# A change to a kernel

A Trainium2 kernel in raw Bass. Each change is traced through the code before it is run; then its result is given, and at the end why.

## The inputs

The reference program's inputs, by name, type and shape:

~~~text
x: float32 [2, 1024, 256]
ctx_1024: float32 [2, 77, 256]
mask_Bx1xSxS2_bk1: bool [2, 1, 1024, 77]
mask_Bx1xSxS2_ik1: int32 [2, 1, 1024, 77]
mask_BxSxS2_ik1: int32 [2, 1024, 77]
mask_BxS2_bf1: bool [2, 77]
L0_xattn_Wq: float32 [256, 256]
L0_xattn_bq: float32 [256]
L0_xattn_Wk: float32 [256, 256]
L0_xattn_bk: float32 [256]
L0_xattn_Wv: float32 [256, 256]
L0_xattn_bv: float32 [256]
L0_xattn_Wo: float32 [256, 256]
L0_xattn_bo: float32 [256]
L0_ffn_gate_w: float32 [8, 256]
L0_ffn_gate_b: float32 [8]
L0_ffn_expert_w: float32 [8, 256, 256]
L0_ffn_expert_b: float32 [8, 256]
L1_xattn_wq: float32 [256, 256]
L1_xattn_wk: float32 [256, 256]
L1_xattn_wv: float32 [256, 256]
L1_xattn_wo: float32 [256, 256]
L1_xattn_bo: float32 [256]
L1_ffn_rhs: float32 [256, 256]
L2_xattn_gamma: float32 [256]
L2_xattn_beta: float32 [256]
L2_ffn_gate_weight: float32 [8, 256]
L2_ffn_e_score_correction_bias: float32 [8]
L2_ffn_gate_proj: float32 [8, 128, 256]
L2_ffn_up_proj: float32 [8, 128, 256]
L2_ffn_down_proj: float32 [8, 256, 128]
L3_xattn_Wq: float32 [256, 1024]
L3_xattn_Wk: float32 [256, 256]
L3_xattn_Wv: float32 [256, 256]
L3_xattn_Wo: float32 [1024, 256]
L3_xattn_rel_pos_bias: float32 [16, 768]
L3_ffn_router_w: float32 [256, 8]
L3_ffn_router_b: float32 [8]
L3_ffn_w1: float32 [8, 256, 1024]
L3_ffn_b1: float32 [8, 1024]
L3_ffn_w2: float32 [8, 1024, 256]
L3_ffn_b2: float32 [8, 256]
L3_ffn_ow1: float32 [256, 1024]
L3_ffn_ob1: float32 [1024]
L3_ffn_ow2: float32 [1024, 256]
L3_ffn_ob2: float32 [256]
~~~

## The kernel

This version passes the check below. Parts that the changes do not touch are left out, as marked.

~~~python
import numpy as np
import concourse.bass as bass
from concourse import mybir
from contextlib import ExitStack
F32 = mybir.dt.float32
F32R = mybir.dt.float32r
BF16 = mybir.dt.bfloat16
I32 = mybir.dt.int32
U8 = mybir.dt.uint8
ALU = mybir.AluOpType
ACT = mybir.ActivationFunctionType
AX = mybir.AxisListType
P = 128
NT = 16
TB = 8
D = 256
CL = 77
HC = 8 * CL
QC = 4 * CL
NEG = -float(2 ** 50)
MAGIC = 12582912.0
NJ = 23
CAP = 320
OVER = 2048 - CAP
NS3 = 8 * CAP + OVER
BLK0 = [0, 1, 3, 4, 6]
BLKN = [2, 3, 2, 3, 2]
C_IDX = 0
C_THR = 8
C_TRI = 16
C_END = 80
C_E320 = 264
C_KIND = 272
C_VIND = 276
C_IDX4 = 531
C_ALL = 535
class Lane:
    def __init__(self, sem, clock):
        self.sem, self.n, self.prog, self.seen = sem, 0, [], {}
        self.t, self.at, self.clock = 0.0, 0.0, clock
    def wait(self, *toks):
        for k in toks:
            if k is None:
                continue
            if isinstance(k, list):
                self.wait(*k)
                continue
            sem, v, t = k
            self.at = max(self.at, t)
            if self.seen.get(sem, 0) < v:
                self.seen[sem] = v
                self.prog.append((0, sem, v))
    def put(self, cost, fn, sem, inc):
        start = max(self.t, self.at)
        self.t = start + cost
        self.at = 0.0
        self.prog.append((1, fn, sem, inc))
        self.clock["emitted"] += 1
        self.clock["last"] = self.t
        return self.t
    def quiet(self, cost, fn):
        self.put(cost, fn, None, 0)
    def do(self, cost, fn, late=120.0):
        t = self.put(cost, fn, self.sem, 1)
        self.n += 1
        self.clock["last"] = t + late
        return (self.sem, self.n, t + late)
    def play(self, eng):
        for kind, a, *b in self.prog:
            if kind == 0:
                eng.wait_ge(a, b[0])
            else:
                i = a(eng)
                if b[0] is not None:
                    i.then_inc(b[0], b[1])
class Ring:
    def __init__(self, n):
        self.q = [(i, []) for i in range(n)]
    def get(self):
        while not self.q:
            yield
        return self.q.pop(0)
    def free(self, i, *toks):
        self.q.append((i, list(toks)))
    def after(self, *toks):
        self.q = [(i, t + list(toks)) for i, t in self.q]
def bc(ap, dims):
    return bass.AP(tensor=ap.tensor, offset=ap.offset, ap=[list(ap.ap[0])] + [list(d) for d in dims])
def build_model(nc, I, out, last=8):
    ctx = ExitStack()
    with ctx:
        def sb(name, shape, dt=F32):
            return ctx.enter_context(nc.sbuf_tensor("s_" + name, shape, dt))
        def sem(name):
            return ctx.enter_context(nc.semaphore("q_" + name))
        clock = {"emitted": 0, "last": 0.0}
        PE, AC, DV, PO, SP = (Lane(sem(n), clock) for n in ("pe", "act", "dve", "pool", "sp"))
        ps = ctx.enter_context(nc.psum_tensor("ps", [P, 8, 512], F32))
        X = sb("X", [P, NT, D])
        XN = sb("XN", [P, NT, D])
        XNT = sb("XNT", [P, 2, 2, 512])
        QT = sb("QT", [P, 2, 2, 512])
        PB = sb("PB", [P, 3, 640])
        PT = sb("PT", [P, 2, 640])
        ATT = sb("ATT", [P, 2, D])
        OT = sb("OT", [P, 2, 2, 128])
        R1 = sb("R1", [P, 8600])
        R2 = sb("R2", [P, 6144])
        R3 = sb("R3", [P, 2560])
        R4 = sb("R4", [P, 2048])
        CT = sb("CT", [P, 2, 2, CL])
        CTS = sb("CTS", [P, 2, 2, CL])
        CN = sb("CN", [P, 2, D + 1])
        CST = sb("CST", [P, C_ALL])
        ROPE = sb("ROPE", [P, TB, 2, 64])
        IDN = sb("IDN", [P, P])
        SELF = sb("SELF", [P, 640])
        VAUG = sb("VAUG", [P, 2, 16, 17])
        KT = sb("KT", [P, 2, CL])
        ONE1 = sb("ONE1", [1, P])
        XS = sb("XS", [P, 2, D])
        XST = sb("XST", [P, 2, 2, 128])
        YB = sb("YB", [P, 3, D])
        GA = sb("GA", [P, 4, D])
        HB = sb("HB", [P, 2, 2, 128])
        HT = sb("HT", [P, 2, 128])
        LG = sb("LG", [P, 2, 8, 8])
        RT = sb("RT", [P, 2, 12, 64])
        RV = sb("RV", [P, 2, 24, 8])
        SLOT = sb("SLOT", [P, 2, 2, 8], I32)
        EIDF = sb("EIDF", [P, 2, 24])
        EID = sb("EID", [P, 2, 24], I32)
        ST = sb("ST", [P, 4, 24])
        SM = sb("SM", [P, 4, 32])
        SMI = sb("SMI", [P, 4, 4], I32)
        MX = sb("MX", [P, 4, 8])
        REC = sb("REC", [P, 4, 8])
        ONES = sb("ONES", [33, P], F32R)
        BR = sb("BR", [33, 2816], F32R)
        MKR = sb("MKR", [97, 4096], BF16)
        MK = MKR[0:CL, :].rearrange("p (l n) -> p l n", l=2)
        MROW = MKR[96:97, 0:2 * QC].rearrange("p (b n) -> p b n", b=2)
        ZROW = MKR[96:97, 1024:1160]
        SELB = sb("SELB", [CL, QC], BF16)
        UB = sb("UB", [P, P], BF16)
        OB = sb("OB", [P, P], BF16)
        MB = sb("MB", [P, 2, 84], BF16)
        RSQ = sb("RSQ", [P, 2, 256], BF16)
        RSC = sb("RSC", [P, 256])
        LSC = sb("LSC", [P, 2, 4, 4])
        GB = sb("GB", [P, 32])
        GBET = sb("GBET", [P, 2, D])
        QB = sb("QB", [P, 2])
        KB = sb("KB", [P, 2])
        GW = sb("GW", [P, 3, 2, 8])
        B1 = sb("B1", [P, 9, 8])
        xs_d = [nc.dram_tensor(f"xs{b}", [NJ * P, D], F32, kind="Internal").ap() for b in range(2)]
        ys_d = [nc.dram_tensor(f"ys{b}", [NJ * P, D], F32, kind="Internal").ap() for b in range(2)]
        xs3_d = nc.dram_tensor("xs3", [NS3, D], F32, kind="Internal").ap()
        ys3_d = nc.dram_tensor("ys3", [NS3, D], F32, kind="Internal").ap()
        def cst(col, dims, parts=P):
            return bc(CST[0:parts, col:col + 1], dims)
        T = {}
        counts = {}
        dsem = {}
        def dma(lane, key, o, i, cost=650.0, late=2500.0, **kw):
            if key not in dsem:
                dsem[key] = sem("d_" + key)
            counts[key] = counts.get(key, 0) + 16
            t = lane.put(cost, lambda e: e.dma_start(o, i, **kw), dsem[key], 16)
            return (dsem[key], counts[key], t + late)
        def need(*key):
            key = key if len(key) > 1 else key[0]
            while key not in T:
                yield
            return T[key]
        tok = None
        for g in range(4):
            T["x", 0, g] = dma(SP, f"x{g}", X[:, 4 * g:4 * g + 4, :], I["x"][4 * g:4 * g + 4].rearrange("t p d -> p t d"))
            if g == 0:
                dma(SP, "cst", CST[:, :], I["cst"])
                dma(SP, "cst", IDN[:, :], I["idn"])
                dma(SP, "cst", SELF[0:CL, :], I["sel"])
                dma(SP, "cst", CT[:, 0, :, :], I["ctxT"][0].rearrange("(k p) c -> p k c", p=P))
                dma(SP, "cst", CT[:, 1, :, :], I["ctxT"][1].rearrange("(k p) c -> p k c", p=P))
        W0 = R1[:, 0:2048].rearrange("p (w k n) -> p w k n", w=4, k=2)
        W1 = R1[:, 2048:4096].rearrange("p (w k n) -> p w k n", w=4, k=2)
        KX = [R1[:, 4096 + 2252 * l:4096 + 2252 * l + 1232].rearrange("p (b h n) -> p b h n", b=2, h=2) for l in range(2)]
        VX = [R1[:, 4096 + 2252 * l + 1232:4096 + 2252 * (l + 1)].rearrange("p (b h k n) -> p b h k n", b=2, h=2, k=5) for l in range(2)]
        WQ3 = R1[:, 0:2048].rearrange("p (k n) -> p k n", k=2)
        VWO = R1[:, 2048:7168].rearrange("p (b h k n) -> p b h k n", b=2, h=2, k=5)
        KBD = R1[:, 7168:8400].rearrange("p (b g n) -> p b g n", b=2, g=4)
        EW = R2[:, 0:4096].rearrange("p (k e n) -> p k e n", k=2, e=8)
        GU = R2[:, 0:4096].rearrange("p (k e n) -> p k e n", k=2, e=8)
        DN = R2[:, 4096:6144].rearrange("p (e n) -> p e n", e=8)
        VTF = R3[:, 0:2560].rearrange("p (o h n) -> p o h n", o=2, h=2)
        RB = R3[:, 0:2464].rearrange("p (s n) -> p s n", s=2)
        WO3 = R4[:, 0:2048].rearrange("p (r n) -> p r n", r=8)
        QRT = R4[:, 0:2048].rearrange("p (s n) -> p s n", s=4)
        WK3 = QT[:, 0, 0, :].rearrange("p (k n) -> p k n", k=2)
        WV3 = QT[:, 0, 1, :].rearrange("p (k n) -> p k n", k=2)
        KR = QT[:, 1, :, :]
        for w, n in enumerate(("L0_Wk", "L0_Wv", "L0_Wq", "L0_Wo")):
            T["w0", w] = dma(SP, f"w0{w}", W0[:, w], I[n].rearrange("(k p) n -> p k n", p=P))
        dma(SP, "vec", QB[:, :], I["bq"])
        dma(SP, "vec", KB[:, :], I["bk"])
        BVR = GA[0:1, 0, :]
        dma(SP, "vec", BVR, I["bv"])
        MKI = YB[0:CL, :, :].rearrange("p s d -> p (s d)").bitcast(I32)[:, 0:512]
        MKU = MKI.bitcast(U8)
        dma(SP, "vec", MKI, I["m0T"])
        RAW = GA[0:1, 1:3, :]
        T["vec"] = dma(SP, "vec", RAW, I["bo01"])
        dma(SP, "cst2", UB_F := XS[:, 0, 0:128], I["umat"])
        dma(SP, "cst2", ROPE[:, :, :, :], I["rope"])
        dma(SP, "cst2", GB[:, 0:8], I["gb0"].partition_broadcast(P))
        dma(SP, "cst2", GB[:, 8:16], I["cb2"].partition_broadcast(P))
        dma(SP, "cst2", GB[:, 16:24], I["rb3"].partition_broadcast(P))
        dma(SP, "cst2", GBET[:, 0, :], I["gamma"].partition_broadcast(P))
        dma(SP, "cst2", GBET[:, 1, :], I["beta"].partition_broadcast(P))
        for k, n in enumerate(("gw0", "gw2", "rw3")):
            dma(SP, "cst2", GW[:, k], I[n].rearrange("(k p) e -> p k e", p=P))
        dma(SP, "cst2", B1[:, :, :], I["b1"])
        dma(SP, "cst2", CN[0:CL, 0, 0:D], I["ctx"][0])
        T["cst2"] = dma(SP, "cst2", CN[0:CL, 1, 0:D], I["ctx"][1])
        T["cst"] = (dsem["cst"], counts["cst"], 6000.0)
        sco = Ring(2)
        gen = Ring(4)
        rXNT, rQT, rPB, rPT, rATT, rOT = Ring(2), Ring(2), Ring(3), Ring(2), Ring(2), Ring(2)
        rST, rMX, rREC = Ring(4), Ring(4), Ring(4)
        rXS, rXST, rYB, rHB, rHT = Ring(2), Ring(2), Ring(3), Ring(2), Ring(2)
        def bank(g, cols=512, parts=P, off=0):
            return ps[0:parts, 4 + g, off:off + cols]
        def mm(o, l, r, start, stop, n, dt="f", mark=False, tp=None):
            cost = {"f": max(4 * n / 2.4, 107.0), "r": max(n / 2.4, 107.0), "b": max(n / 2.4, 30.0)}[dt]
            f = lambda e: e.matmul(o, l, r, start=start, stop=stop)
            if mark:
                return PE.do(cost, f, late=230.0)
            PE.quiet(cost, f)
        def tr(o, i, parts=P, mark=False):
            f = lambda e: e.transpose(o, i, IDN[0:parts, 0:parts])
            if mark:
                return PE.do(56.0, f, late=230.0)
            PE.quiet(56.0, f)
        def act(o, i, fn, n, **kw):
            return AC.do(60 + 93 * len(kw) + n / 1.2, lambda e: e.activation(o, i, fn, **kw))
        def tt(o, a, b_, op, n):
            return DV.do(65 + n / 0.96, lambda e: e.tensor_tensor(o, a, b_, op=op))
        def ts(o, a, s1, s2, op0, op1, n):
            return DV.do(65 + n / 0.96, lambda e: e.tensor_scalar(o, a, s1, s2, op0=op0, op1=op1)) if op1 is not None else \
                DV.do(65 + n / 0.96, lambda e: e.tensor_scalar(o, a, s1, None, op0=op0))
        def stt(o, a, s, b_, op0, op1, n):
            return DV.do(65 + n / 0.96, lambda e: e.scalar_tensor_tensor(o, a, s, b_, op0=op0, op1=op1))
        def red(o, a, op, n, negate=False):
            return DV.do(65 + n / 0.96, lambda e: e.tensor_reduce(o, a, axis=AX.X, op=op, negate=negate))
        def vcopy(o, a, n):
            return DV.do(65 + n / 0.96, lambda e: e.tensor_copy(o, a))
        def recip(o, a, n):
            return DV.do(65 + 6.4 * n, lambda e: e.reciprocal(o, a))
        def pts(o, a, s1, s2, op0, op1, n):
            return PO.do(200 + n / 1.2, lambda e: e.tensor_scalar(o, a, s1, s2, op0=op0, op1=op1))
        def ptt(o, a, b_, op, n):
            return PO.do(150 + 2.5 * n / 1.2, lambda e: e.tensor_tensor(o, a, b_, op=op))
        def consts():
            Z = XST[:, :, :, :].rearrange("p a b c -> p (a b c)")
            z = DV.do(300, lambda e: e.memset(Z, 0.0))
            SP.wait(z)
            for k, (d, n) in enumerate(((xs_d[0], NJ * 2 * P), (xs_d[1], NJ * 2 * P), (xs3_d, NS3 * 2))):
                full = n // 2 // P * 2 * P
                T["zero", k] = dma(SP, f"z{k}", d[0:full // 2, :].rearrange("(p r) d -> p (r d)", p=P), bc(Z[:, 0:1], [[0, full // 2 // P], [1, 256]]))
                if full < n:
                    T["zero", k] = dma(SP, f"z{k}", d[full // 2:, :], Z[0:(n - full) // 2, 0:256])
            rXST.after(T["zero", 0], T["zero", 1], T["zero", 2])
            yield
            DV.wait(T["cst"])
            DV.do(100, lambda e: e.memset(PB[:, :, HC:640], 0.0))
            DV.do(100, lambda e: e.memset(CN[0:CL, :, D:D + 1], 1.0))
            DV.do(100, lambda e: e.memset(VAUG[0:CL, :, :, 16:17], 1.0))
            T["sel"] = vcopy(SELB[:, :], SELF[0:CL, 0:QC], QC)
            DV.do(100, lambda e: e.memset(ONE1[:, :], 1.0))
            DV.do(100, lambda e: e.memset(ZROW, 0.0))
            DV.do(100, lambda e: e.memset(MB[:, :, :], 0.0))
            DV.do(100, lambda e: e.memset(OB[:, :], 1.0))
            DV.do(100, lambda e: e.memset(BR[:, :].bitcast(F32), 0.0))
            ONF = HB[0:33, 0, 0, :]
            o = DV.do(100, lambda e: e.memset(ONF, 1.0))
            DV.wait(o)
            o = vcopy(ONES[:, :], ONF, P)
            rHB.after(o)
            yield
            DV.wait(T["vec"])
            T["mk", 0] = ts(MK[:, 0, :], MKU, NEG, None, ALU.mult, None, 2048)
            rYB.after(T["mk", 0])
            h = vcopy(BR[0:1, 2304:2816], RAW, 512)
            DV.wait(h, o)
            T["br", 0] = tt(BR[32:33, 2304:2816], RAW.rearrange("p s d -> p (s d)"), BR[0:1, 2304:2816].bitcast(F32), ALU.subtract, 512)
            yield
            DV.wait(T["cst2"])
            T["cst2b"] = vcopy(UB[:, :], UB_F, P)
            rXS.after(T["cst2b"])
            T["cts"] = ts(CTS[:, :, :, :], CT[:, :, :, :], 1.0 / 16, None, ALU.mult, None, 308)
            yield
        def ln4(src, toks, dst, wfree):
            s, fr = yield from rST.get()
            DV.wait(fr, toks)
            sm = SM[:, s]
            for i in range(4):
                a = DV.do(335, lambda e, i=i: e.bn_stats(ST[:, s, 6 * i:6 * i + 6], src[:, i, :]))
            yield
            DV.wait(a)
# ... lines 311 to 316 left out
            v1 = ts(ve, var, 0.0, 1e-5, ALU.max, ALU.add, 4)
            PO.wait(v1)
            pts(nm, mean, -1.0, 0.0, ALU.mult, ALU.add, 4)
            w = pts(h, ve, -0.5, 0.0, ALU.mult, ALU.add, 4)
# ... lines 321 to 326 left out
            yield
            PO.wait(k, w)
            for _ in range(3):
                k = ptt(a_, y, y, ALU.mult, 4)
                PO.wait(k)
                k = ptt(b_, a_, h, ALU.mult, 4)
                PO.wait(k)
                k = pts(a_, b_, 1.5, 1.0, ALU.add, ALU.mult, 4)
                PO.wait(k)
                k = ptt(y, y, a_, ALU.mult, 4)
                PO.wait(k)
                yield
            PO.wait(wfree)
            for i in range(4):
                k = pts(dst[:, i, :], src[:, i, :], nm[:, i:i + 1], y[:, i:i + 1], ALU.add, ALU.mult, 660)
# ... lines 342 to 345 left out
        def xn_chunk(b, c, layer):
            t0 = 8 * b + 4 * c
            toks = []
            if layer == 0:
                toks.append((yield from need("x", 0, 2 * b + c)))
            else:
                for t in range(t0, t0 + 4):
                    toks.append((yield from need("x", layer, t)))
            k = yield from ln4(X[:, t0:t0 + 4, :], toks, XN[:, t0:t0 + 4, :], xfree.get((b, c), []))
            T["xn", layer, b, c] = k
            return k
        def xn_turn(b, c, k):
# ... lines 358 to 360 left out
            for i in range(2):
                g, gf = yield from gen.get()
                PE.wait(gf, k)
                for j in range(2):
                    for h in range(2):
                        p = tr(bank(g, 128, off=128 * (2 * j + h)), XN[:, t0 + 2 * i + j, 128 * h:128 * h + 128], mark=(j + h == 2))
                AC.wait(fr, p)
                o = XNT[:, s, :, 256 * i:256 * i + 256].rearrange("p h (j n) -> p j h n", j=2)
                done.append(act(o, bank(g).rearrange("p (j h n) -> p j h n", j=2, h=2), ACT.Copy, 512))
# ... lines 370 to 373 left out
        WA = [W0, W1]
        def kv01(l, b):
            yield from need("sel")
            w = WA[l]
            for h in range(2):
                g, gf = yield from gen.get()
                PE.wait(gf, T["cst"], (yield from need(f"w{l}", 0)))
                for k in range(2):
                    p = mm(bank(g, CL), w[:, 0, k, 128 * h:128 * h + 128], CT[:, b, k, :], k == 0, k == 1, CL, mark=k == 1)
                kt = KT[:, b, :]
                DV.wait(p, T.get(("kt", b)), T["vec"])
                if l == 0:
                    a = ts(kt, bank(g, CL), KB[:, h:h + 1], None, ALU.add, None, CL)
                else:
                    a = vcopy(kt, bank(g, CL), CL)
                gen.free(g, a)
                DV.wait(a, T["cst"])
                a = tt(KX[l][:, b, h, :].rearrange("p (j c) -> p j c", j=4), bc(kt, [[0, 4], [1, CL]]), cst(C_KIND, [[1, 4], [0, CL]]), ALU.mult, QC)
                T["kt", b] = a
                T["kx", l, b, h] = a
                yield
            g, gf = yield from gen.get()
            PE.wait(gf, (yield from need(f"w{l}", 1)), T["vec"])
            for k in range(2):
                p = mm(bank(g, D, CL), CT[:, b, k, :], w[:, 1, k, :], k == 0, k == 1 and l == 1, D, mark=k == 1)
            if l == 0:
                p = mm(bank(g, D, CL), ONE1[0:1, 0:CL], BVR, False, True, D, mark=True)
            AC.wait(p, T.get(("va", b)), T["sel"])
            a = act(VAUG[0:CL, b, :, 0:16], bank(g, D, CL).rearrange("p (h d) -> p h d", h=16), ACT.Copy, D)
            gen.free(g, a)
            yield
            for h in range(2):
                g, gf = yield from gen.get()
                PE.wait(gf, a)
                for j in range(5):
                    n = 17 * BLKN[j]
                    h0 = 8 * h + BLK0[j]
                    r = VAUG[0:CL, b, h0:h0 + BLKN[j], :].rearrange("p h d -> p (h d)")
                    p = mm(bank(g, n, off=51 * j), SELF[0:CL, 128 * j:128 * j + 128], r, True, True, n, mark=j == 4)
                for j in range(5):
                    n = 17 * BLKN[j]
# ... lines 415 to 421 left out
        def lnq01(l, b, c):
# ... lines 423 to 428 left out
            for h in range(2):
                g, gf = yield from gen.get()
                PE.wait(gf, done, (yield from need(f"w{l}", 2)))
                for k in range(2):
                    p = mm(bank(g), w[:, 2, k, 128 * h:128 * h + 128], XNT[:, s, k, :], k == 0, k == 1, 512, mark=k == 1)
                AC.wait(p, fr)
                if l == 0:
                    AC.wait(T["vec"])
                    a.append(act(QT[:, q, h, :], bank(g), ACT.Identity, 512, bias=QB[:, h:h + 1]))
                else:
# ... lines 439 to 444 left out
        def softmax(sl, mask):
# ... lines 446 to 455 left out
            yield
            AC.wait(a)
            a = act(PB[:, e, 0:HC], PB[:, e, 0:HC], ACT.Exp, HC)
            yield
            return e, a
        def turn(e, tok):
            u, uf = yield from rPT.get()
            g, gf = yield from gen.get()
            PE.wait(gf, tok)
            for j in range(4):
                p = tr(bank(g, 128, off=128 * j), PB[:, e, 128 * j:128 * j + 128], mark=j == 3)
            AC.wait(uf, p)
            a1 = act(PT[:, u, 0:512], bank(g), ACT.Copy, 512)
            gen.free(g, a1)
# ... lines 470 to 520 left out
        def tail01(l, t):
# ... lines 522 to 529 left out
            rATT.free(o, p)
            AC.wait(p, uf)
            a = act(OT[:, u, :, :].rearrange("p k n -> p (k n)"), bank(g, 256), ACT.Copy, 256)
            gen.free(g, a)
# ... lines 534 to 547 left out
            yield
        def first_max(v, oh, tmp, m, n, idx, tok, g=8):
            DV.wait(tok)
            a = red(m, v, ALU.max, g * n)
            DV.wait(a)
# ... lines 553 to 566 left out
        def RV_SCR(m, g):
            return bass.AP(tensor=m.tensor, offset=m.offset + 8, ap=[list(m.ap[0]), [1, g]])
        def r8(b, k):
            return RT[:, b, k, :].rearrange("p (t e) -> p t e", e=8)
        def logits(b, layer, wi, bias):
            outs = []
            for c in range(2):
                k = yield from xn_chunk(b, c, layer)
                s, done, pt = yield from xn_turn(b, c, k)
                g, gf = yield from gen.get()
                PE.wait(gf, done, T["cst2"])
                for i in range(4):
                    for k in range(2):
                        p = mm(bank(g, 8, off=8 * i), XNT[:, s, k, 128 * i:128 * i + 128], GW[:, wi, k, :], k == 0, k == 1, 8, mark=i + k == 4)
                rXNT.free(s, p)
                xfree[b, c] = pt
                DV.wait(p, T.get(("lgfree", b)), T["cst2"])
                o = LG[:, b, 4 * c:4 * c + 4, :]
                src = bank(g, 32).rearrange("p (t e) -> p t e", e=8)
                if bias is None:
                    a = vcopy(o, src, 32)
                else:
                    a = tt(o, src, bc(GB[:, bias:bias + 1], [[0, 4], [1, 8]]), ALU.add, 32)
                gen.free(g, a)
                outs.append(a)
                yield
            return outs
        def dispatch(b, layer, oh1, oh2, tok):
            DV.wait(tok, T.get(("mbfree", b)))
            a = tt(MB[:, b, 0:64], RT[:, b, oh1, :], RT[:, b, oh2, :], ALU.add, 64)
            yield
# ... lines 598 to 636 left out
            yield
            sl = vcopy(SLOT[:, b, :, :], sf, 16)
            t3 = XST_E(b)
            a = tt(t3, bc(end[0:1, :], [[0, NJ], [1, 8]]), cst(C_END, [[8, NJ], [1, 8]], 1), ALU.is_le, NJ * 8)
            DV.wait(a)
            yield
# ... lines 643 to 646 left out
            yield
            PO.wait(sl, T["zero", b], T.get(("xsfree", b)), T["xn", layer, b, 0], T["xn", layer, b, 1])
            sc = []
            for t in range(8):
                for k in range(2):
                    sc = scatter(b, xs_d[b], XN[:, 8 * b + t, :], SLOT[:, b, k, t:t + 1])
                yield
            T["xs", layer, b] = sc
            for c in range(2):
                xfree[b, c] = xfree[b, c] + [sc]
        def XST_E(b):
            return RT[0:1, b, 2:5, :].rearrange("p k n -> p (k n)")[:, 0:8 * NJ].rearrange("p (j e) -> p j e", e=8)
        def scatter(b, dst, src, idx):
            key = f"sc{b}"
            if key not in dsem:
                dsem[key] = sem("d_" + key)
            counts[key] = counts.get(key, 0) + 16
            t = PO.put(1040, lambda e: e.indirect_dma_start(out=dst[:, :], out_offset=bass.IndirectOffsetOnAxis(ap=idx, axis=0), in_=src, in_offset=None), dsem[key], 16)
            return (dsem[key], counts[key], t + 2500)
        def gather(key, src, dst, idx):
            if key not in dsem:
                dsem[key] = sem("d_" + key)
            counts[key] = counts.get(key, 0) + 16
            t = PO.put(1040, lambda e: e.indirect_dma_start(out=dst, out_offset=None, in_=src[:, :], in_offset=bass.IndirectOffsetOnAxis(ap=idx, axis=0)), dsem[key], 16)
            return (dsem[key], counts[key], t + 2500)
        def route0(b):
            lg = yield from logits(b, 1, 0, 0)
            l8 = LG[:, b]
            rv = lambda k: RV[:, b, k, :]
            a = yield from first_max(l8, r8(b, 0), r8(b, 8), rv(0), 8, C_IDX, lg)
            DV.wait(a)
            a = stt(r8(b, 2), r8(b, 0), -1e30, l8, ALU.mult, ALU.add, 64)
            yield
            a = yield from first_max(r8(b, 2), r8(b, 1), r8(b, 8), rv(2), 8, C_IDX, a)
            T["lgfree", b] = a
            d = tt(rv(4), rv(2), rv(0), ALU.subtract, 8)
            AC.wait(d)
            e = act(rv(5), rv(4), ACT.Exp, 8)
            yield
            DV.wait(e)
            s = ts(rv(4), rv(5), 1.0, None, ALU.add, None, 8)
            DV.wait(s)
            s = recip(rv(6), rv(4), 8)
            DV.wait(s)
            s = tt(rv(7), rv(5), rv(6), ALU.mult, 8)
            T["gate", 1, b] = s
            yield from dispatch(b, 1, 0, 1, a)
        def route2(b):
            lg = yield from logits(b, 5, 1, None)
            l8 = LG[:, b]
            rv = lambda k: RV[:, b, k, :]
            AC.wait(lg)
            a = act(r8(b, 0), l8, ACT.Exp, 64, scale=-1.0)
            T["lgfree", b] = a
# ... lines 701 to 750 left out
        def expert(layer, b, j):
# ... lines 752 to 765 left out
            rXS.free(s, p)
            AC.wait(p, uf)
            a = act(XST[:, u, :, :].rearrange("p k n -> p (k n)"), bank(g, 256), ACT.Copy, 256)
            gen.free(g, a)
# ... lines 770 to 786 left out
            else:
# ... lines 788 to 795 left out
                yield
                AC.wait(p, hf)
                a = act(HB[:, hb, 0, :], bank(g, 128), ACT.Tanh, 128, scale=0.5)
                yield
# ... lines 800 to 809 left out
                rHB.free(hb, p)
                AC.wait(p, tf)
                a = act(HT[:, ht, :], bank(g, 128), ACT.Copy, 128)
                gen.free(g, a)
# ... lines 814 to 823 left out
            if j % 2:
                AC.wait(p, yf)
                a = act(YB[:, y, :], bank(g, D), ACT.Copy, D)
            else:
# ... lines 828 to 836 left out
        EWF = R2[:, :]
        def load_eid(e, b, j):
            if "r" not in regs:
                regs["r"] = e.alloc_register("eidr")
            i = e.reg_load(regs["r"], EID[0:1, b, j:j + 1])
            regs["v"] = e.snap(regs["r"], min_val=0, max_val=7)
            return i
        def combine(layer, b, t):
# ... lines 845 to 849 left out
            s, sf = yield from rGA.get()
            PO.wait(sf, ys)
            for k in range(2):
                gs.append((2 * s + k, gather(f"ga{s}{k}", ys_d[b], GA[:, 2 * s + k, :], SLOT[:, b, k, t:t + 1])))
# ... lines 854 to 867 left out
        def rhs_quant():
# ... lines 869 to 886 left out
            for k in range(2):
                g, gf = yield from gen.get()
                PE.wait(gf, a, T["cst"])
                for h in range(2):
                    p = tr(bank(g, 128, off=128 * h), raw[:, h, 128 * k:128 * k + 128], mark=h == 1)
                AC.wait(p)
                c = act(RSQ[:, k, :], bank(g, 256), ACT.Copy, 256)
                gen.free(g, c)
# ... lines 895 to 902 left out
            for h in range(2):
                p = mm(bank(g, 128, off=128 * h), onf, raw[:, h, 0:128], True, True, 128, mark=h == 1)
            AC.wait(p)
            T["rhs"] = [act(RSC[:, :], bank(g, 256), ACT.Copy, 256), c]
            gen.free(g, T["rhs"][0])
# ... lines 908 to 910 left out
        QTB = sb("QTB", [P, 2, 2, 128], BF16)
        rQTB = Ring(2)
        def quant(b, c):
# ... lines 914 to 940 left out
            for i in range(4):
# ... lines 942 to 946 left out
                pts_.append(p)
                AC.wait(p, uf)
                q = act(QTB[:, u, :, :].rearrange("p k n -> p (k n)"), bank(g, 256), ACT.Copy, 256)
                gen.free(g, q)
# ... lines 951 to 969 left out
        def att2(b, c):
# ... lines 971 to 986 left out
            yield
            AC.wait(a, ef)
            for i in range(4):
                x = act(PB[:, e, CL * i:CL * i + CL], bank(g, CL, off=CL * i), ACT.Exp, CL, bias=MX[:, m, i:i + 1])
# ... lines 991 to 998 left out
            rPB.free(e, p)
            AC.wait(p, uf)
            a = act(PT[0:CL, u, 0:512], bank(g, 512, CL), ACT.Copy, 512)
            gen.free(g, a)
            yield
            O = XN[:, t0:t0 + 4, :]
# ... lines 1005 to 1017 left out
            for i in range(4):
                PO.wait(T["x", 4, t0 + i], T["cst2"])
                z = ptt(X[:, t0 + i, :], X[:, t0 + i, :], GBET[:, 1, :], ALU.add, 256)
            k = yield from ln4(O, [v], O, [])
# ... lines 1022 to 1036 left out
        def prep3():
# ... lines 1038 to 1059 left out
            for b in range(2):
# ... lines 1061 to 1085 left out
                T["krfree"] = [a, p]
                AC.wait(p, z1)
                yield
                v = bank(g, QC).rearrange("p (h c) -> p h c", c=CL)
# ... lines 1090 to 1096 left out
                for kv in range(4):
# ... lines 1098 to 1104 left out
                    yield
                DV.wait(p, z2, T.get("vtfree"))
                for pr in range(8):
                    kv = pr // 2
# ... lines 1109 to 1113 left out
                for h in range(2):
                    for j in range(5):
# ... lines 1116 to 1118 left out
                        for n, q in enumerate(prs):
                            p = mm(bank(g, D), VTF[:, q % 2, h, 128 * j:128 * j + 128], WO3[:, 4 * h + q, :], n == 0, n == len(prs) - 1, D, mark=True)
                        AC.wait(p, used)
                        w = act(VWO[:, b, h, j, :], bank(g, D), ACT.Copy, D)
                        gen.free(g, w)
# ... lines 1124 to 1132 left out
        def ln3(b, c):
            k = yield from xn_chunk(b, c, 6)
            s, done, pt = yield from xn_turn(b, c, k)
            xfree[b, c] = pt
            T["q3", b, c] = (s, done)
            T["q3use", b, c] = []
        def att3(t, h):
# ... lines 1140 to 1165 left out
            yield
            PO.wait(a)
            a = ptt(QT[:, u, 0, :], QT[:, u, 0, :], QT[:, u, 1, :], ALU.add, 512)
            yield
# ... lines 1170 to 1173 left out
            rT1.free(u, p)
            AC.wait(p, wf)
            a = act(QRT[:, w, :], bank(g), ACT.Copy, 512)
            gen.free(g, a)
# ... lines 1178 to 1193 left out
            r, rf = yield from rREC.get()
            DV.wait(tok, rf)
            p8 = PB[:, e, 0:HC].rearrange("p (h c) -> p h c", c=CL)
            m, mf = yield from rMX.get()
# ... lines 1198 to 1226 left out
        def route3(b):
# ... lines 1228 to 1288 left out
            yield
            PO.wait(sl, T["zero", 2], T["xn", 7, b, 0], T["xn", 7, b, 1])
            for t in range(8):
                sc = scatter(b, xs3_d, XN[:, 8 * b + t, :], SLOT[:, b, 0, t:t + 1])
# ... lines 1293 to 1298 left out
        FW = [R2[:, 0:4096], XN[:, :, :].rearrange("p t d -> p (t d)")]
        FWD = []
# ... lines 1301 to 1320 left out
        def ffn3(e, r0, n, final):
# ... lines 1322 to 1330 left out
            full, rest = n // 128, n % 128
            SP.wait(sf, T["xs3", 0], T["xs3", 1], [T["x", 7, t] for t in range(NT)])
            d = dma(SP, f"x3{s}", XS3[:, s, 0:full, :], xs3_d[r0:r0 + 128 * full, :].rearrange("(t p) d -> p t d", p=P))
            if rest:
# ... lines 1335 to 1353 left out
            for m in range(8):
                g, gf = yield from gen.get()
                PE.wait(gf, xt, fw)
                for k in range(2):
                    p = mm(bank(g, n), w1[:, k, 128 * m:128 * m + 128], XT3[u][:, k, 0:n], k == 0, k == 1, n, mark=k == 1)
                AC.wait(p, vf)
                a = act(HT3[v][:, m, 0:n], bank(g, n), ACT.Relu, n, bias=B1[:, e, m:m + 1])
                gen.free(g, a)
# ... lines 1362 to 1392 left out
        def final3(t):
            ys = yield from need("ys3")
            while len(ys) < NY3:
                yield
            s, sf = yield from rGA.get()
            PO.wait(sf, ys)
            d = gather(f"ga{s}0", ys3_d, GA[:, 2 * s, :], SLOT[:, t // 8, 0, t % 8:t % 8 + 1])
            yield
            DV.wait(d)
            a = tt(X[:, t, :], X[:, t, :], GA[:, 2 * s, :], ALU.add, D)
            rGA.free(s, a)
            T["x", 8, t] = a
            yield
        def store(t):
            a = yield from need("x", last, t)
            SP.wait(a)
            T["out", t] = dma(SP, "out", out[t], X[:, t, :])
            yield
# ... lines 1411 to 1434 left out
        def rhs_quant_after():
            SP.wait(T["mk", 1])
            yield from rhs_quant()
# ... lines 1438 to 1468 left out
        def prep3_after():
            yield from need("br", 3)
            yield from need("rhs")
            SP.wait((yield from need("mk", 2)))
            DV.wait(T["br", 3])
            yield from prep3()
        def stream(b):
            out_ = []
            if last >= 1:
                out_ += [kv01(0, b)]
                for c in range(2):
                    out_.append(lnq01(0, b, c))
                for t in range(8 * b, 8 * b + 8):
                    out_ += [att01(0, t, 0), att01(0, t, 1), tail01(0, t)]
            if last >= 2:
                out_.append(route0(b))
                out_ += [expert(1, b, j) for j in range(NJ)]
                out_ += [combine(1, b, t) for t in range(8)]
            if last >= 3:
                out_.append(kv01(1, b))
                for c in range(2):
                    out_.append(lnq01(1, b, c))
                for t in range(8 * b, 8 * b + 8):
                    out_ += [att01(1, t, 0), att01(1, t, 1), tail01(1, t)]
            if last >= 4:
                out_ += [quant(b, 0), quant(b, 1)]
            if last >= 5:
                out_ += [att2(b, 0), att2(b, 1)]
            if last >= 6:
                out_.append(route2(b))
                out_ += [expert(5, b, j) for j in range(NJ)]
                out_ += [combine(5, b, t) for t in range(8)]
            if last >= 7:
                for c in range(2):
                    out_.append(ln3(b, c))
                    for t in range(8 * b + 4 * c, 8 * b + 4 * c + 4):
                        out_ += [att3(t, 0), att3(t, 1)]
            if last >= 8:
                out_.append(route3(b))
            return out_
        def joint():
            out_ = [consts(), loads()]
            if last >= 5:
                out_.append(loads2())
            if last >= 6:
                out_.append(loads3())
            if last >= 7:
                out_.append(prep3_after())
            if last >= 8:
                out_ += [weights3(e) for e in range(9)]
            return out_
        def ends():
            out_ = []
            if last >= 8:
                out_ += [ffn3(*c) for c in chunks3]
                out_ += [final3(t) for t in range(NT)]
            return out_ + [store(t) for t in range(NT)]
        streams = [(joint(), 3, 0.0), (stream(0), 5, 0.0), (stream(1), 5, 4000.0), (ends(), 3, 0.0)]
        active = []
        pend = [list(s[0]) for s in streams]
        idle = 0
        while any(pend) or active:
            for k, (_, w, bias) in enumerate(streams):
                while pend[k] and sum(a[1] == k for a in active) < w:
                    active.append([bias, k, pend[k].pop(0)])
            moved = False
            for a in sorted(active, key=lambda a: a[0]):
                was = clock["emitted"]
                try:
                    next(a[2])
                except StopIteration:
                    active.remove(a)
                    moved = True
                if clock["emitted"] != was:
                    a[0] = clock["last"]
                    moved = True
                if moved:
                    break
            idle = 0 if moved else idle + 1
            if idle > 4:
                raise RuntimeError("no task can go on: " + str(active))
        SP.wait(T["out", NT - 1], [(dsem[k], v, 0.0) for k, v in counts.items() if k[0:2] in ("ys", "sc", "z0", "z1", "z2")])
        with nc.Block() as block:
            @block.sync
            def _(e):
                SP.play(e)
            @block.gpsimd
            def _(e):
                PO.play(e)
            @block.scalar
            def _(e):
                AC.play(e)
            @block.vector
            def _(e):
                DV.play(e)
            @block.tensor
            def _(e):
                PE.play(e)
_OUTS = [((2, 1024, 256), 'float32')]
def _layout(A):
    f32 = np.float32
    L = {}
    a = {k: np.asarray(v) for k, v in A.items()}
    L["x"] = a["x"].reshape(NT, P, D)
    ctx = a["ctx_1024"]
    L["ctx"] = ctx
    L["ctxT"] = ctx.transpose(0, 2, 1)
    L["m0T"] = a["mask_Bx1xSxS2_bk1"].reshape(2048, CL).T.copy().view(np.int32)
    L["m1T"] = a["mask_Bx1xSxS2_ik1"].reshape(2048, CL).T
# ... lines 1578 to 1630 left out
def kernel(**inputs):
    import concourse.bacc as _bacc
    from concourse.bass_utils import run_bass_kernel_spmd as _run
    nc = _bacc.Bacc("TRN2", target_bir_lowering=False, num_devices=1)
    L = _layout(inputs)
    arrays = {f"in_{k}_dram": v for k, v in L.items()}
    I = {k: nc.dram_tensor(f"in_{k}_dram", v.shape, mybir.dt.from_np(v.dtype), kind="ExternalInput").ap() for k, v in L.items()}
    o = nc.dram_tensor("out_0_dram", (NT, P, D), F32, kind="ExternalOutput").ap()
    build_model(nc, I, o)
    r = _run(nc, [arrays], core_ids=[0])
    return r.results[0]["out_0_dram"].reshape(2, 1024, D)
~~~

## The check

Each version is built for the chip and then run in the instruction-level simulator with its race detector on. The run must end, and the outputs must be finite and agree with the reference within bounds. A version can fail by a data race, a semaphore race, a deadlock, NaN or inf, wrong values, a read of memory that it has not written, or a refusal by the build. The simulator fills memory that was never written with NaN and refuses most reads of bytes that still belong to an earlier tile.

## Change 1, to the kernel above

~~~diff
--- before.py
+++ after.py
@@ -34,10 +34,17 @@
 C_VIND = 276
 C_IDX4 = 531
 C_ALL = 535
+class Token:
+    __slots__ = ("sem", "v", "t")
+    def __init__(self):
+        self.sem, self.v, self.t = None, None, None
+class Steps:
+    def __init__(self):
+        self.ops, self.held = [], {}
 class Lane:
-    def __init__(self, sem, clock):
-        self.sem, self.n, self.prog, self.seen = sem, 0, [], {}
-        self.t, self.at, self.clock = 0.0, 0.0, clock
+    def __init__(self, sem, box):
+        self.sem, self.n, self.prog, self.seen, self.box = sem, 0, [], {}, box
+        self.t = 0.0
     def wait(self, *toks):
         for k in toks:
             if k is None:
@@ -45,26 +52,33 @@
             if isinstance(k, list):
                 self.wait(*k)
                 continue
-            sem, v, t = k
-            self.at = max(self.at, t)
-            if self.seen.get(sem, 0) < v:
-                self.seen[sem] = v
-                self.prog.append((0, sem, v))
-    def put(self, cost, fn, sem, inc):
-        start = max(self.t, self.at)
+            self.box.held.setdefault(self, []).append(k)
+    def put(self, cost, fn, counter=None, late=0.0):
+        tok = Token() if counter is not None else None
+        self.box.ops.append((self, self.box.held.pop(self, []), cost, fn, counter, tok, late))
+        return tok
+    def quiet(self, cost, fn):
+        self.put(cost, fn)
+    def own(self):
+        self.n += 1
+        return self.sem, self.n, 1
+    def do(self, cost, fn, late=120.0):
+        return self.put(cost, fn, self.own, late)
+    def commit(self, op):
+        _, waits, cost, fn, counter, tok, late = op
+        start = self.t
+        for k in waits:
+            start = max(start, k.t)
+            if self.seen.get(k.sem, 0) < k.v:
+                self.seen[k.sem] = k.v
+                self.prog.append((0, k.sem, k.v))
         self.t = start + cost
-        self.at = 0.0
-        self.prog.append((1, fn, sem, inc))
-        self.clock["emitted"] += 1
-        self.clock["last"] = self.t
-        return self.t
-    def quiet(self, cost, fn):
-        self.put(cost, fn, None, 0)
-    def do(self, cost, fn, late=120.0):
-        t = self.put(cost, fn, self.sem, 1)
-        self.n += 1
-        self.clock["last"] = t + late
-        return (self.sem, self.n, t + late)
+        if counter is None:
+            self.prog.append((1, fn, None, 0))
+        else:
+            tok.sem, tok.v, inc = counter()
+            tok.t = self.t + late
+            self.prog.append((1, fn, tok.sem, inc))
     def play(self, eng):
         for kind, a, *b in self.prog:
             if kind == 0:
@@ -93,8 +107,8 @@
             return ctx.enter_context(nc.sbuf_tensor("s_" + name, shape, dt))
         def sem(name):
             return ctx.enter_context(nc.semaphore("q_" + name))
-        clock = {"emitted": 0, "last": 0.0}
-        PE, AC, DV, PO, SP = (Lane(sem(n), clock) for n in ("pe", "act", "dve", "pool", "sp"))
+        box = Steps()
+        PE, AC, DV, PO, SP = (Lane(sem(n), box) for n in ("pe", "act", "dve", "pool", "sp"))
         ps = ctx.enter_context(nc.psum_tensor("ps", [P, 8, 512], F32))
         X = sb("X", [P, NT, D])
         XN = sb("XN", [P, NT, D])
@@ -163,12 +177,18 @@
         T = {}
         counts = {}
         dsem = {}
-        def dma(lane, key, o, i, cost=650.0, late=2500.0, **kw):
+        def arrives(key):
             if key not in dsem:
                 dsem[key] = sem("d_" + key)
-            counts[key] = counts.get(key, 0) + 16
-            t = lane.put(cost, lambda e: e.dma_start(o, i, **kw), dsem[key], 16)
-            return (dsem[key], counts[key], t + late)
+            def counter():
+                counts[key] = counts.get(key, 0) + 16
+                return dsem[key], counts[key], 16
+            return counter
+        def dma(lane, key, o, i, cost=650.0, late=2000.0, **kw):
+            n = 1
+            for st, c in o.ap:
+                n *= c
+            return lane.put(cost, lambda e: e.dma_start(o, i, **kw), arrives(key), late + n * 4 / 330)
         def need(*key):
             key = key if len(key) > 1 else key[0]
             while key not in T:
@@ -182,7 +202,7 @@
                 dma(SP, "cst", IDN[:, :], I["idn"])
                 dma(SP, "cst", SELF[0:CL, :], I["sel"])
                 dma(SP, "cst", CT[:, 0, :, :], I["ctxT"][0].rearrange("(k p) c -> p k c", p=P))
-                dma(SP, "cst", CT[:, 1, :, :], I["ctxT"][1].rearrange("(k p) c -> p k c", p=P))
+                T["cst"] = dma(SP, "cst", CT[:, 1, :, :], I["ctxT"][1].rearrange("(k p) c -> p k c", p=P))
         W0 = R1[:, 0:2048].rearrange("p (w k n) -> p w k n", w=4, k=2)
         W1 = R1[:, 2048:4096].rearrange("p (w k n) -> p w k n", w=4, k=2)
         KX = [R1[:, 4096 + 2252 * l:4096 + 2252 * l + 1232].rearrange("p (b h n) -> p b h n", b=2, h=2) for l in range(2)]
@@ -223,7 +243,6 @@
         dma(SP, "cst2", B1[:, :, :], I["b1"])
         dma(SP, "cst2", CN[0:CL, 0, 0:D], I["ctx"][0])
         T["cst2"] = dma(SP, "cst2", CN[0:CL, 1, 0:D], I["ctx"][1])
-        T["cst"] = (dsem["cst"], counts["cst"], 6000.0)
         sco = Ring(2)
         gen = Ring(4)
         rXNT, rQT, rPB, rPT, rATT, rOT = Ring(2), Ring(2), Ring(3), Ring(2), Ring(2), Ring(2)
@@ -240,8 +259,8 @@
         def tr(o, i, parts=P, mark=False):
             f = lambda e: e.transpose(o, i, IDN[0:parts, 0:parts])
             if mark:
-                return PE.do(56.0, f, late=230.0)
-            PE.quiet(56.0, f)
+                return PE.do(107.0, f, late=230.0)
+            PE.quiet(107.0, f)
         def act(o, i, fn, n, **kw):
             return AC.do(60 + 93 * len(kw) + n / 1.2, lambda e: e.activation(o, i, fn, **kw))
         def tt(o, a, b_, op, n):
@@ -657,18 +676,9 @@
         def XST_E(b):
             return RT[0:1, b, 2:5, :].rearrange("p k n -> p (k n)")[:, 0:8 * NJ].rearrange("p (j e) -> p j e", e=8)
         def scatter(b, dst, src, idx):
-            key = f"sc{b}"
-            if key not in dsem:
-                dsem[key] = sem("d_" + key)
-            counts[key] = counts.get(key, 0) + 16
-            t = PO.put(1040, lambda e: e.indirect_dma_start(out=dst[:, :], out_offset=bass.IndirectOffsetOnAxis(ap=idx, axis=0), in_=src, in_offset=None), dsem[key], 16)
-            return (dsem[key], counts[key], t + 2500)
+            return PO.put(1040, lambda e: e.indirect_dma_start(out=dst[:, :], out_offset=bass.IndirectOffsetOnAxis(ap=idx, axis=0), in_=src, in_offset=None), arrives(f"sc{b}"), 2400)
         def gather(key, src, dst, idx):
-            if key not in dsem:
-                dsem[key] = sem("d_" + key)
-            counts[key] = counts.get(key, 0) + 16
-            t = PO.put(1040, lambda e: e.indirect_dma_start(out=dst, out_offset=None, in_=src[:, :], in_offset=bass.IndirectOffsetOnAxis(ap=idx, axis=0)), dsem[key], 16)
-            return (dsem[key], counts[key], t + 2500)
+            return PO.put(1040, lambda e: e.indirect_dma_start(out=dst, out_offset=None, in_=src[:, :], in_offset=bass.IndirectOffsetOnAxis(ap=idx, axis=0)), arrives(key), 2400)
         def route0(b):
             lg = yield from logits(b, 1, 0, 0)
             l8 = LG[:, b]
@@ -1523,31 +1533,60 @@
                 out_ += [ffn3(*c) for c in chunks3]
                 out_ += [final3(t) for t in range(NT)]
             return out_ + [store(t) for t in range(NT)]
-        streams = [(joint(), 3, 0.0), (stream(0), 5, 0.0), (stream(1), 5, 4000.0), (ends(), 3, 0.0)]
+        def take(ops):
+            for op in ops:
+                op[0].commit(op)
+        def begin(op):
+            t = op[0].t
+            for k in op[1]:
+                if k.v is None:
+                    return None
+                t = max(t, k.t)
+            return t
+        take(box.ops)
+        streams = [(joint(), 3, 1), (stream(0), 5, 0), (stream(1), 5, 2), (ends(), 3, 3)]
         active = []
         pend = [list(s[0]) for s in streams]
-        idle = 0
+        seq = 0
         while any(pend) or active:
-            for k, (_, w, bias) in enumerate(streams):
+            for k, (_, w, prio) in enumerate(streams):
                 while pend[k] and sum(a[1] == k for a in active) < w:
-                    active.append([bias, k, pend[k].pop(0)])
+                    active.append([(prio, seq), k, pend[k].pop(0), [], {}])
+                    seq += 1
+            active.sort(key=lambda a: a[0])
             moved = False
-            for a in sorted(active, key=lambda a: a[0]):
-                was = clock["emitted"]
+            for a in list(active):
+                if a[3]:
+                    continue
+                box.ops, box.held = [], a[4]
                 try:
                     next(a[2])
                 except StopIteration:
                     active.remove(a)
                     moved = True
-                if clock["emitted"] != was:
-                    a[0] = clock["last"]
-                    moved = True
-                if moved:
-                    break
-            idle = 0 if moved else idle + 1
-            if idle > 4:
+                a[3], a[4] = box.ops, box.held
+                if a[3] and a not in active:
+                    active.append(a)
+                    a[2] = iter(())
+            best = None
+            for a in active:
+                if not a[3]:
+                    continue
+                own = [op[5] for op in a[3]]
+                if any(k.v is None and k not in own for op in a[3] for k in op[1]):
+                    continue
+                t = begin(a[3][0])
+                if best is None or t < best[0]:
+                    best = (t, a)
+            if best is not None:
+                take(best[1][3])
+                best[1][3] = []
+            elif not moved:
                 raise RuntimeError("no task can go on: " + str(active))
-        SP.wait(T["out", NT - 1], [(dsem[k], v, 0.0) for k, v in counts.items() if k[0:2] in ("ys", "sc", "z0", "z1", "z2")])
+        for k, v in counts.items():
+            if k == "out" or k[0:2] in ("ys", "sc", "z0", "z1", "z2"):
+                SP.prog.append((0, dsem[k], v))
+        print("EST", [l.t for l in (PE, AC, DV, PO, SP)])
         with nc.Block() as block:
             @block.sync
             def _(e):
~~~

### Trace

1. The hunks, in order.
- `Token` and `Steps` are new classes. `Lane` takes `box` in place of `clock`.
- `wait` stores tokens in `box.held`. `put` stores an op in `box.ops`. `commit` later emits the waits, advances time, and assigns the semaphore and its value.
- `arrives(key)` moves the count of each DMA semaphore to commit time. `dma` takes its delay from `o.ap`.
- `T["cst"]` becomes the token of the fifth "cst" DMA instead of a hand-made tuple.
- A transpose costs 107 in the estimate. `scatter` and `gather` use `arrives`.
- The driver steps every task that has no pending segment, then commits the segment with the earliest start.
- The closing waits are appended straight to `SP.prog`. A print is added.
- No tensor, shape, bank, pool or operand changes.

2. Semaphore values at commit. For a lane, `own` does `self.n += 1` at the moment its instruction is appended, so value n belongs to the nth incrementing instruction of that lane's program. Consumers hold the same `Token` object and read `k.v` at their own commit. A first trip on DV: the memset of `Z` commits with v=1, and `SP.wait(z)` is held for the first zero DMA, which then emits `(0, q_dve, 1)`. The numbering stays right under any commit order.

3. Can an op commit with an unresolved token? A segment is refused if `k.v is None and k not in own` holds for any wait in it. Tokens in `own` are resolved by earlier ops of the same segment, because `take` goes in order. For the first op `begin` may return None, but its waits predate the segment's own tokens, so the filter has already removed that case. `t < best[0]` therefore never meets None.

4. A cycle among pending segments? Every wait names a token made before the waiting op, and a generator step runs whole. The oldest pending segment depends only on committed work, so something can always commit while any segment is pending. The appended programs are consistent with one global order, in which each wait follows its increment. No instruction-level wait cycle can form from this.

5. Waits carried over a yield, as in `DV.wait(a)` then `yield` in `dispatch`. `box.held = a[4]` before `next`, and `a[3], a[4] = box.ops, box.held` after it, keep them with the task until its next put on that lane. In `rhs_quant_after`, `SP.wait(T["mk", 1])` stays for the task's next SP op. A wait would be lost only where a task ends without another put on that lane. No printed task does so; hidden endings cannot be checked.

6. Task bookkeeping. On StopIteration the task is removed; if the last step emitted ops it is appended again with `iter(())`, committed, and removed on a later pass. `active.remove(a)` compares lists, but `(prio, seq)` is unique. A blocked task re-enters `need` or `Ring.get` harmlessly. Nothing is dropped.

7. DMA counts. The five "cst" DMAs are committed in order by `take(box.ops)`, giving 16, 32, 48, 64, 80; `T["cst"]` has v=80, equal to the old tuple. "cst2" and "vec" likewise use their last value. For `sc0`, all scatters come from one stream's tasks in order, and `T["xs", layer, b]` is the last of sixteen. The end waits use the totals of `out`, `ys*`, `sc*` and `z*`, so every output store is covered; the removed wait on `T["out", NT - 1]` is subsumed.

8. Order that held only through a shared lane is the real danger, since commit order changes. First place: ONE1. Its memset comes after the instruction behind `T["sel"]`, yet the V part of `kv01` reads `ONE1[0:1, 0:CL]` on PE after `PE.wait(gf, ..., T["vec"])`. Is anything ordering the two? Generation of banks: kv01(0,0) takes 0, kv01(0,1) takes 1, then 2 and 3 for h=1. Each is freed with its DV token, so the V parts get banks 0 and 1 with `gf` naming the h=0 DV result. `consts`' second segment starts near the cst arrival, 6·650+2000+239 ≈ 6.1 us. The kv01 segment starts at weight arrival, 10·650+2000+794 ≈ 9.3 us. The memset thus precedes the h=0 DV op on DV, and PE waits for that later op.

9. Second place: IDN. `xn_turn` prints only `PE.wait(gf, k)` before its transposes. The cst wait on PE comes from kv01's K part, committed at about 9.3 us. The first layer norm gets x0 at 650+2000+1588 ≈ 4.2 us, spends four bn_stats, three Newton rounds of about 1.16 us, then four Pool passes of 750 ns, and ends near 13 us. The K part therefore stands first in the PE program and brings the wait for 80. Lines 358 to 360 are left out and may also wait; the printed costs leave about 3.7 us of margin.

10. VAUG and PB. The VAUG ones column is written before `T["sel"]`, and AC waits for that token before the copy that PE then waits for. The PB pad is in that same DV segment ahead of `T["sel"]`; PE inherits it through the V path before attention. `MB`, `BR` and `ONES` are in the same segment, and `T["br", 0]` follows `DV.wait(h, o)`.

11. Register use: `load_eid` sets `regs["v"]` at play time. Segments still commit whole, so no foreign load can enter between load and use inside one segment. Expert's inner lines are left out.

12. Rings held across tasks. QT has two slots, and the first layer's two `lnq01` tasks of stream 0 can hold both until attention ends. Could c=1 of a stream take the last slot before c=0, blocking the `att01` tasks? Its x arrives later (8.1 against 4.2 us), and passes are sorted by `(prio, seq)`, so c=0 asks first. Stream 1 (8.8 and 9.4 us) waits until stream 0 frees, and again c=0 is ahead. Tokens freed early are kept in the ring, so reuse is still guarded. For `ln3`, width 5 keeps `ln3(b,1)` back behind the four `att3` pairs, leaving a slot for the other stream.

13. The stuck test is stricter: with no committable segment and no StopIteration it raises at once. A task that progresses without ops while nothing is pending would trip it. The printed yields mostly follow an emission or poll for another task; hidden ones in `loads` and `weights3` cannot be judged.

14. Weighing: the token mechanism keeps explicit dependencies exact, and arithmetic and storage are unchanged. The riskiest access is PE's read of `IDN` without a token of its own. It closes through kv01's `PE.wait(gf, T["cst"], ...)`, which the estimates commit first. The residual risk is a ring deadlock or a lane-order race in lines left out. The forecast is a pass.

Verdict before the run: it passes the check (chance of passing: 66 in 100).

### Result

The version failed with a data race.

~~~text
RaceCondition: Single-core race (core 0)
READ(s_ONE1) without proper synchronization with prior op WRITE(s_ONE1) which is DVE instruction #15, but this READ is only synchronized with DVE instructions through #0.
Prior Instruction I-4188 : DVE Memset out=[dt.float32@s_ONE1_set:[[128, 1], [1, 128]]] mode=Const constant=1065353216  update:S[q_dve]++1
Current Instruction I-7460 :  PE Matmult out=[dt.float32@ps_set+3584:[[4096, 77], [1, 256]]] in=[dt.float32@s_GA_set:[[1024, 1], [1, 256]], dt.float32@s_ONE1_set:[[128, 1], [1, 77]]] start_tensor_calc=False stop_tensor_calc=True tile_size=(32, 128) tile_position=(0, 0)  update:S[q_pe]++1
~~~

## Trying a fix

The PE `Matmult` reads `s_ONE1` and `s_GA`, so it is the bias matmul in the V part of `kv01`. Its PSUM offset 3584 is 7*512, so `bank(3)`. The writer is DVE #15, the memset of `ONE1`; PE has waited for DVE only through #0. Step 8 named this pair but miscounted banks. With equal start times, `t < best[0]` keeps the earlier task, so stream 0 likely commits both K segments first and takes banks 1, 2 and 3, with stream 1 on 0. Bank 3 then comes from the ring with no token. The new driver's commit and step order set this off. A token for the memset, waited for by its reader, orders the two whatever the bank. The `IDN` reads in `xn_turn` and `turn`, and `turn`'s `PB` pad read, name no token of their own either.

~~~diff
--- before.py
+++ after.py
@@ -297,5 +297,5 @@
             DV.do(100, lambda e: e.memset(VAUG[0:CL, :, :, 16:17], 1.0))
             T["sel"] = vcopy(SELB[:, :], SELF[0:CL, 0:QC], QC)
-            DV.do(100, lambda e: e.memset(ONE1[:, :], 1.0))
+            T["one1"] = DV.do(100, lambda e: e.memset(ONE1[:, :], 1.0))
             DV.do(100, lambda e: e.memset(ZROW, 0.0))
             DV.do(100, lambda e: e.memset(MB[:, :, :], 0.0))
@@ -380,5 +380,5 @@
             for i in range(2):
                 g, gf = yield from gen.get()
-                PE.wait(gf, k)
+                PE.wait(gf, k, T["cst"])
                 for j in range(2):
                     for h in range(2):
@@ -413,5 +413,5 @@
                 yield
             g, gf = yield from gen.get()
-            PE.wait(gf, (yield from need(f"w{l}", 1)), T["vec"])
+            PE.wait(gf, (yield from need(f"w{l}", 1)), T["vec"], T["one1"])
             for k in range(2):
                 p = mm(bank(g, D, CL), CT[:, b, k, :], w[:, 1, k, :], k == 0, k == 1 and l == 1, D, mark=k == 1)
@@ -481,5 +481,5 @@
             u, uf = yield from rPT.get()
             g, gf = yield from gen.get()
-            PE.wait(gf, tok)
+            PE.wait(gf, tok, T["cst"], T["sel"])
             for j in range(4):
                 p = tr(bank(g, 128, off=128 * j), PB[:, e, 128 * j:128 * j + 128], mark=j == 3)
~~~

The V part's PE program now waits for the DVE count of the `ONE1` memset before its matmuls. `need("sel")` makes sure that `T["one1"]` exists, because one step of `consts` sets both, and that step depends only on "cst", so no cycle arises. The waits for "cst" and "sel" name early tokens and add no storage. The remaining risk is another shared-lane order or a shared DMA count, likely in left-out lines such as those of `expert`, that this first race hid. Chance of passing: 66 in 100.

The patched version passed the check.

The run confirms that naming the `ONE1` memset cures the race; the patched version was not run on a chip. It takes nothing of the change back: it only adds PE waits, for `T["one1"]` in the V part, for `T["cst"]` in `xn_turn`, and for `T["cst"]` and `T["sel"]` in `turn`. The waits in `xn_turn` and `turn` were not tested alone. Whether another wait already covers those reads is not settled, since lines 358 to 360 and what `tok` covers are left out. `Lane.commit` skips counts PE has already waited for.

## Why change 1 failed

The rule comes from the message and the Trainium skill's overview: engines run in parallel and only semaphores order them. Before the change, an incidental earlier PE wait, likely a recycled slot's token, can have protected the same V-part line; the printed lines do not pin which. A chip has the same gap and could read a stale `ONE1`. The cost estimates put the memset microseconds earlier, so harm is possible rather than certain (not run).

The trace in hindsight. Step 8 picked the right buffer and asked the right question, then closed it by assuming that the streams alternate: "then 2 and 3 for h=1". It did not apply the strict `t < best[0]` to the tie, nor reckon that a slot is taken when a generator is stepped, before its segment commits. The times 6.1 and 9.3 us place the memset early only in the estimate; they give PE no wait.

Step 10 is thin for `MB`, `BR` and `ONES`, though no fault is shown there: being "in the same segment" orders nothing for another engine, and these writes stand after `T["sel"]`. A reader on another engine needs a wait, direct or through a third engine's token, for a DVE token at or after the write; the `T["br", 0]` that the step cites is one, where a reader waits for it.

Step 14 carries the error on: it calls PE's read of `IDN` the riskiest access, although the unguarded read of `ONE1` was in printed code.

To carry over. When a change alters the order in which tasks take ring slots or emit work, list each cross-engine read that has no token of its own for its writer. Treat a first-use slot as carrying no wait, and replay the slot hand-out with the scheduler's tie rule.
